# Retimed slot table in the few-tiles path: stage-one K and query transposes, start of the second stage, and tail of the FFN stage

A Trainium2 kernel in raw Bass, reviewed for correctness before it was run.

## The reference

~~~python
import numpy as np
import jax
import jax.numpy as jnp
def _softmax(x, axis=-1):
    return jax.nn.softmax(x, axis=axis)
def _gelu(x):
    return jax.nn.gelu(x, approximate=True)
def _silu(x):
    return jax.nn.silu(x)
def _sigmoid(x):
    return jax.nn.sigmoid(x)
def _layernorm(x, axis=-1, eps=1e-05):
    m = jnp.mean(x, axis=axis, keepdims=True)
    v = jnp.var(x, axis=axis, keepdims=True)
    return (x - m) / jnp.sqrt(v + eps)
def _scatter_add(tgt, idx, src, axis=0):
    return tgt.at[idx].add(src)
def _segment_sum(src, seg, n):
    return jax.ops.segment_sum(src, seg, n)
kernel_name = 'mk_perceiver_d1_seqx_r2_5fee95'
def setup_inputs(seed: int=0):
    np.random.seed(seed)
    _w = jnp.asarray
    def _rec_inputs():
        import jax
        import jax.numpy as jnp
        _rk = jax.random.key(seed)
        x = -0.0002928 + 1 * jax.random.normal(jax.random.fold_in(_rk, 1), (32, 64, 512), jnp.float32)
        _lenS = 64 - jax.random.randint(jax.random.fold_in(_rk, 7), (32,), 0, max(1, 64 // 4) + 1, jnp.int32)
        _lenS2 = 1601 - jax.random.randint(jax.random.fold_in(_rk, 8), (32,), 0, max(1, 1601 // 4) + 1, jnp.int32)
        _ctx_1024P = jax.random.normal(jax.random.fold_in(_rk, 11), (32, 16, 512), jnp.float32)
        _ctx_1024c = jax.random.dirichlet(jax.random.fold_in(_rk, 511), 0.3 * jnp.ones((16,), jnp.float32), (32, 1601))
        _ctx_1024t = jnp.einsum('bsk,bkd->bsd', _ctx_1024c, _ctx_1024P)
        _ctx_1024t = _ctx_1024t * jax.lax.rsqrt(jnp.mean(jnp.square(_ctx_1024t)) + 1e-12) * 0.953939
        ctx_1024 = 2.81802e-05 + 1.00001 * (_ctx_1024t + 0.3 * jax.random.normal(jax.random.fold_in(_rk, 611), (32, 1601, 512), jnp.float32))
        _validS = jnp.arange(64)[None, :] < _lenS[:, None]
        _validS2 = jnp.arange(1601)[None, :] < _lenS2[:, None]
        _causal = jnp.tril(jnp.ones((64, 64), dtype=bool))
        mask_BxS2_bk0 = jnp.logical_not(jnp.broadcast_to(_validS2[:, :], (32, 1601)))
        return (x, ctx_1024, mask_BxS2_bk0)
    x, ctx_1024, mask_BxS2_bk0 = _rec_inputs()
    def _L0_xattn_setup():
        import jax, jax.numpy as jnp
        import numpy as np
        NUM_HEADS, NUM_KV, HEAD_DIM, WIDTH = (4, 1, 128, 512)
        MASK_FILL = -2.3819763e+38
        def _apply_rope(x, positions, max_wavelength=10000.0):
            d = x.shape[-1]
            freq_exp = 2.0 / d * jnp.arange(d // 2, dtype=jnp.float32)
            timescale = max_wavelength ** freq_exp
            radians = positions[..., None].astype(jnp.float32) / timescale
            radians = radians[..., None, :]
            sin, cos = (jnp.sin(radians), jnp.cos(radians))
            x1, x2 = jnp.split(x, 2, axis=-1)
            out = jnp.concatenate([x1 * cos - x2 * sin, x2 * cos + x1 * sin], axis=-1)
            return out.astype(x.dtype)
        def _rmsnorm(x, scale):
            var = jnp.mean(jnp.square(x.astype(jnp.float32)), axis=-1, keepdims=True)
            normed = x * jax.lax.rsqrt(var + 1e-06)
            return (normed * (1 + scale)).astype(x.dtype)
        key = jax.random.key(seed)
        ks = jax.random.split(key, 7)
        B, T, S = (8, 256, 1024)
        return {'x': jax.random.normal(ks[0], (B, T, WIDTH), jnp.float32), 'mem_seq': jax.random.normal(ks[1], (B, S, WIDTH), jnp.float32), 'mem_mask': jax.random.randint(ks[2], (B, S), 0, 2).astype(bool), 'rms_scale': jax.random.normal(ks[3], (WIDTH,), jnp.float32) * 0.02, 'q_w': jax.random.normal(ks[4], (NUM_HEADS, WIDTH, HEAD_DIM), jnp.float32) / np.sqrt(WIDTH), 'kv_w': jax.random.normal(ks[5], (2, NUM_KV, WIDTH, HEAD_DIM), jnp.float32) / np.sqrt(WIDTH), 'out_w': jax.random.normal(ks[6], (NUM_HEADS, HEAD_DIM, WIDTH), jnp.float32) / np.sqrt(NUM_HEADS * HEAD_DIM)}
    _L0_xattn_all = _L0_xattn_setup()
    _L0_xattn_in = {k: v for k, v in _L0_xattn_all.items() if k in ('rms_scale', 'q_w', 'kv_w', 'out_w')}
    del _L0_xattn_all
    def _L0_attn_setup():
        import jax, jax.numpy as jnp
        import numpy as np
        D_MODEL = 512
        NUM_HEADS = 16
        D_K = D_MODEL // NUM_HEADS
        BATCH, SEQ = (2, 1024)
        key = jax.random.key(seed)
        k = jax.random.split(key, 5)
        std = np.sqrt(2.0 / (D_MODEL + D_MODEL)).astype(np.float32)
        return {'x': jax.random.normal(k[0], (BATCH, SEQ, D_MODEL), dtype=jnp.float32), 'WQ': jax.random.normal(k[1], (D_MODEL, D_MODEL), dtype=jnp.float32) * std, 'WK': jax.random.normal(k[2], (D_MODEL, D_MODEL), dtype=jnp.float32) * std, 'WV': jax.random.normal(k[3], (D_MODEL, D_MODEL), dtype=jnp.float32) * std, 'WO': jax.random.normal(k[4], (D_MODEL, D_MODEL), dtype=jnp.float32) * std}
    _L0_attn_all = _L0_attn_setup()
    _L0_attn_in = {k: v for k, v in _L0_attn_all.items() if k in ('WQ', 'WK', 'WV', 'WO')}
    del _L0_attn_all
    def _L0_ffn_setup():
        import jax, jax.numpy as jnp
        import numpy as np
        EPS = 1e-06
        LN_EPS = 1e-05
        def _absmean_core(W):
            gamma = jnp.mean(jnp.abs(W)) + EPS
            Ws = W / gamma
            Wq = jnp.sign(Ws) * jnp.minimum(jnp.round(jnp.abs(Ws)), 1.0)
            return (Wq, gamma)
        @jax.custom_vjp
        def absmean(W):
            return _absmean_core(W)[0]
        def _absmean_fwd(W):
            Wq, gamma = _absmean_core(W)
            return (Wq, gamma)
        def _absmean_bwd(gamma, g):
            return (g / gamma,)
        absmean.defvjp(_absmean_fwd, _absmean_bwd)
        def layernorm(x, w, b, eps=LN_EPS):
            mu = jnp.mean(x, axis=-1, keepdims=True)
            var = jnp.mean((x - mu) ** 2, axis=-1, keepdims=True)
            return (x - mu) * jax.lax.rsqrt(var + eps) * w + b
        key = jax.random.key(seed)
        k1, k2, k3 = jax.random.split(key, 3)
        d, h = (512, 2048)
        B, T = (8, 1024)
        return {'x': jax.random.normal(k1, (B, T, d), jnp.float32), 'W_fc': jax.random.normal(k2, (h, d), jnp.float32), 'ln_w': jnp.ones((h,), jnp.float32), 'ln_b': jnp.zeros((h,), jnp.float32), 'W_proj': jax.random.normal(k3, (d, h), jnp.float32)}
    _L0_ffn_all = _L0_ffn_setup()
    _L0_ffn_in = {k: v for k, v in _L0_ffn_all.items() if k in ('W_fc', 'ln_w', 'ln_b', 'W_proj')}
    del _L0_ffn_all
    return {'x': x, 'ctx_1024': ctx_1024, 'mask_BxS2_bk0': mask_BxS2_bk0, 'L0_xattn_rms_scale': _L0_xattn_in['rms_scale'], 'L0_xattn_q_w': _L0_xattn_in['q_w'], 'L0_xattn_kv_w': _L0_xattn_in['kv_w'], 'L0_xattn_out_w': _L0_xattn_in['out_w'], 'L0_attn_WQ': _L0_attn_in['WQ'], 'L0_attn_WK': _L0_attn_in['WK'], 'L0_attn_WV': _L0_attn_in['WV'], 'L0_attn_WO': _L0_attn_in['WO'], 'L0_ffn_W_fc': _L0_ffn_in['W_fc'], 'L0_ffn_ln_w': _L0_ffn_in['ln_w'], 'L0_ffn_ln_b': _L0_ffn_in['ln_b'], 'L0_ffn_W_proj': _L0_ffn_in['W_proj']}
def reference(x, ctx_1024, mask_BxS2_bk0, L0_xattn_rms_scale, L0_xattn_q_w, L0_xattn_kv_w, L0_xattn_out_w, L0_attn_WQ, L0_attn_WK, L0_attn_WV, L0_attn_WO, L0_ffn_W_fc, L0_ffn_ln_w, L0_ffn_ln_b, L0_ffn_W_proj):
    import jax
    import jax.numpy as jnp
    def _L0_xattn_ref(x, mem_seq, mem_mask, rms_scale, q_w, kv_w, out_w):
        import jax, jax.numpy as jnp
        import numpy as np
        NUM_HEADS, NUM_KV, HEAD_DIM, WIDTH = (4, 1, 128, 512)
        MASK_FILL = -2.3819763e+38
        def _apply_rope(x, positions, max_wavelength=10000.0):
            d = x.shape[-1]
            freq_exp = 2.0 / d * jnp.arange(d // 2, dtype=jnp.float32)
            timescale = max_wavelength ** freq_exp
            radians = positions[..., None].astype(jnp.float32) / timescale
            radians = radians[..., None, :]
            sin, cos = (jnp.sin(radians), jnp.cos(radians))
            x1, x2 = jnp.split(x, 2, axis=-1)
            out = jnp.concatenate([x1 * cos - x2 * sin, x2 * cos + x1 * sin], axis=-1)
            return out.astype(x.dtype)
        def _rmsnorm(x, scale):
            var = jnp.mean(jnp.square(x.astype(jnp.float32)), axis=-1, keepdims=True)
            normed = x * jax.lax.rsqrt(var + 1e-06)
            return (normed * (1 + scale)).astype(x.dtype)
        B, S, _ = mem_seq.shape
        T = x.shape[1]
        G = NUM_HEADS // NUM_KV
        xn = _rmsnorm(x, rms_scale)
        mn = _rmsnorm(mem_seq, rms_scale)
        q = jnp.einsum('BTD,NDH->BTNH', xn, q_w)
        kv = jnp.einsum('BSD,cKDH->cBSKH', mn, kv_w)
        k, v = (kv[0], kv[1])
        q_pos = jnp.broadcast_to(jnp.arange(S, T + S), (B, T))
        k_pos = jnp.broadcast_to(jnp.arange(S), (B, S))
        q = _apply_rope(q, q_pos) * HEAD_DIM ** (-0.5)
        k = _apply_rope(k, k_pos)
        q = q.reshape(B, T, NUM_KV, G, HEAD_DIM)
        logits = jnp.einsum('BTKGH,BSKH->BKGTS', q, k, preferred_element_type=jnp.float32)
        masked = jnp.where(mem_mask[:, None, None, None, :], logits, MASK_FILL)
        probs = jax.nn.softmax(masked, axis=-1).astype(x.dtype)
        enc = jnp.einsum('BKGTS,BSKH->BTKGH', probs, v).reshape(B, T, NUM_HEADS, HEAD_DIM)
        return jnp.einsum('BTNH,NHD->BTD', enc, out_w)
    def _L0_attn_ref(x, WQ, WK, WV, WO):
        import jax, jax.numpy as jnp
        import numpy as np
        D_MODEL = 512
        NUM_HEADS = 16
        D_K = D_MODEL // NUM_HEADS
        BATCH, SEQ = (2, 1024)
        B, S, E = x.shape
        mask = jnp.where(jnp.triu(jnp.ones((S, S), dtype=bool), k=1), -jnp.inf, 0.0).astype(x.dtype)
        def heads(W):
            return (x @ W).reshape(B, S, NUM_HEADS, D_K).transpose(0, 2, 1, 3)
        Q, K, V = (heads(WQ), heads(WK), heads(WV))
        score = jnp.einsum('bhqd,bhkd->bhqk', Q, K) / jnp.sqrt(jnp.asarray(D_K, x.dtype))
        score = score + mask
        score = score - jnp.max(score, axis=-1, keepdims=True)
        score = jnp.exp(score)
        score = score / jnp.sum(score, axis=-1, keepdims=True)
        out = jnp.einsum('bhqk,bhkd->bhqd', score, V)
        out = out.transpose(0, 2, 1, 3).reshape(B, S, E)
        return out @ WO
    def _L0_ffn_ref(x, W_fc, ln_w, ln_b, W_proj):
        import jax, jax.numpy as jnp
        import numpy as np
        EPS = 1e-06
        LN_EPS = 1e-05
        def _absmean_core(W):
            gamma = jnp.mean(jnp.abs(W)) + EPS
            Ws = W / gamma
            Wq = jnp.sign(Ws) * jnp.minimum(jnp.round(jnp.abs(Ws)), 1.0)
            return (Wq, gamma)
        @jax.custom_vjp
        def absmean(W):
            return _absmean_core(W)[0]
        def _absmean_fwd(W):
            Wq, gamma = _absmean_core(W)
            return (Wq, gamma)
        def _absmean_bwd(gamma, g):
            return (g / gamma,)
        absmean.defvjp(_absmean_fwd, _absmean_bwd)
        def layernorm(x, w, b, eps=LN_EPS):
            mu = jnp.mean(x, axis=-1, keepdims=True)
            var = jnp.mean((x - mu) ** 2, axis=-1, keepdims=True)
            return (x - mu) * jax.lax.rsqrt(var + eps) * w + b
        h = jnp.einsum('btd,hd->bth', x, absmean(W_fc))
        h = jax.nn.gelu(h, approximate=False)
        h = layernorm(h, ln_w, ln_b)
        return jnp.einsum('bth,dh->btd', h, absmean(W_proj))
    x = x + _L0_xattn_ref(_layernorm(x, axis=-1), ctx_1024, mask_BxS2_bk0, L0_xattn_rms_scale, L0_xattn_q_w, L0_xattn_kv_w, L0_xattn_out_w)
    x = x + _L0_attn_ref(_layernorm(x, axis=-1), L0_attn_WQ, L0_attn_WK, L0_attn_WV, L0_attn_WO)
    x = x + _L0_ffn_ref(_layernorm(x, axis=-1), L0_ffn_W_fc, L0_ffn_ln_w, L0_ffn_ln_b, L0_ffn_W_proj)
    return x
_drawn_inputs = setup_inputs
def setup_inputs(seed=0):
    import zlib
    import numpy as np
    out = dict(_drawn_inputs(seed))
    spreads = {'L0_ffn_ln_w': (1.0, 0.2), 'L0_ffn_ln_b': (0.0, 0.1)}
    factors = {'L0_xattn_rms_scale': 4.799}
    for name, (base, spread) in spreads.items():
        noise = np.random.default_rng([zlib.crc32(name.encode()), seed]).standard_normal(out[name].shape)
        drawn = base * np.exp(spread * noise) if base else spread * noise
        out[name] = jnp.asarray(drawn.astype(out[name].dtype))
    for name, factor in factors.items():
        out[name] = (out[name] * factor).astype(out[name].dtype)
    return out
~~~

## The kernel before

This version passed the check below.

Parts that the change does not touch are left out, as marked.

~~~python
from contextlib import ExitStack
import numpy as np
import concourse.bass as bass
from concourse import mybir
F32 = mybir.dt.float32
F32R = mybir.dt.float32r
BF = mybir.dt.bfloat16
F16 = mybir.dt.float16
I32 = mybir.dt.int32
U32 = mybir.dt.uint32
U8 = mybir.dt.uint8
ALU = mybir.AluOpType
ACT = mybir.ActivationFunctionType
AX = mybir.AxisListType
B, T, S, D = 32, 64, 1601, 512
NH, HD = 4, 128
NT = 13
LAST = S - 12 * 128
GT = [4, 4, 4, 1]
FT = 4
H2, DK = 16, 32
FF = 2048
FILL = -2.3819763e38
CAUSAL = -1.0e30
CONST, EARLY, LATE, OUTS = 2944, 98304, 84896, 26624
ARENA = CONST + EARLY + LATE + OUTS
# ... lines 27 to 63 left out
def plan_tiles(nc, handle, base, ident, t_id, bank, mask, tmask, kmask, places, seq, picked, onepath):
    QA, QB, QC = Queues(), Queues(), Queues()
# ... lines 66 to 81 left out
    P_ = lambda f: QA.op("pool", f, sem("p_pool"))
# ... lines 83 to 93 left out
    D_ = lambda f, waits=(): QB.op("dve", f, sem("p_dve"), waits)
# ... lines 95 to 131 left out
def few(nc, handle, bank, base, x1d, x2d, x, ctxd, mask, rms, qw, kvw, ow, WQ, WK, WV, WO, Wfc, lnw, lnb,
# ... lines 133 to 185 left out
    def split_lo(name, src, hi, lo, waits, when=None):
        return maybe("dve", lambda e: e.tensor_tensor(lo, src, hi.bitcast(F32), ALU.subtract),
                     sem(name + "_lo"), waits, when)
    def products(dst, terms, s, waits, first=True, last=True, check=False, when=None):
        n = len(terms)
        if when:
# ... lines 192 to 194 left out
        for i, (a, b) in enumerate(terms):
            f = lambda e, i=i, a=a, b=b: e.matmul(
                dst, a, b, start=(first and i == 0), stop=(last and i == n - 1),
                skip_group_check=check)
            t = op("pe", f, sem(s) if (s and i == n - 1) else None, waits if i == 0 else ())
        return t
    def three(ahi, alo, bhi, blo):
# ... lines 202 to 216 left out
    NG = 3
    XR = 3
# ... lines 219 to 222 left out
    KV = early(2, 4, 256)
# ... lines 224 to 248 left out
    NX, NKV, NM, NL, NP, NE = (0, 1), (2, 3), 4, 5, 6, 7
# ... lines 250 to 268 left out
    def fetch(b, t, f, s, waits):
        when = holds("sp", b, t)
        if not when:
            return op("sp", f, s, waits, 16)
        for w in waits:
# ... lines 274 to 312 left out
    def d(*k):
        return [] if any(isinstance(v, int) and v < 0 for v in k) else done[k]
    def stage_square(b, t):
        done["sq"] = maybe("act", lambda e: e.activation(
# ... lines 317 to 324 left out
    def stage_T(b, j):
# ... lines 326 to 331 left out
        th = split_hi("s_x", bk, hi, [tt, *d("kv", k - XR)], holds("act", b, j))
        def low():
            done["x", k] = [th, split_lo("s_x", bk, hi, lo, [th], holds("dve", b, j))]
        at(k - 2, 2.9, low)
        if j == FT - 1:
            cx_free[b] = [tt, done["ssq", b]]
# ... lines 338 to 357 left out
    def stage_rope(b):
        u = b % 2
        tk = done["kvs", b]
        K = KV[:, u, :, 0:128].rearrange("p t (a f) -> p t a f", a=2)
        V = KV[:, u, :, 128:256]
# ... lines 363 to 370 left out
        tb = op("dve", lambda e: e.tensor_tensor(o2[:, :, 1, :], K[:, :, 0, :], s_, ALU.mult),
                sem("s_k2"), [])
        def total():
            done["rope", b] = op("dve", lambda e: e.tensor_tensor(
                k1[:, u, :, :], k1[:, u, :, :], k2[:, u, :, :], ALU.add), sem("s_k3"), [ta, tb])
        at(b * FT + 4, 6.7, total)
        vh, vl = Vh[:, b % 4, :, :], Vl[:, b % 4, :, :]
        tv = op("pool", lambda e: e.tensor_scalar(vh, V, 1.0, 0.0, ALU.mult, ALU.add),
                sem("s_vh"), d("pv", b - 4))
        tw = op("pool", lambda e: e.tensor_tensor(vl, V, vh.bitcast(F32), ALU.subtract),
                sem("s_vl"), [tv])
        done["v", b] = [tv, tw]
        done["kvfree", b] = [ta, tb, tw]
    def stage_KT(b):
        dst = bank[NM][:, :].rearrange("p (t r) -> p t r", t=4)
        tt = transposes(dst, [k1[:, b % 2, t, :] for t in range(FT)], "s_ktT", [done["rope", b], *misc[0]])
        done["ktT", b] = [tt]
        th = split_hi("s_kt", bank[NM][:, :], KTh[:, b % 2, :], [tt, *d("lg", b - 2)])
        def low():
            misc[0] = [th, split_lo("s_kt", bank[NM][:, :], KTh[:, b % 2, :], KTl[:, b % 2, :], [th])]
            done["kt", b] = misc[0]
        at(b * FT + 7, 0.5, low)
    def stage_LG(b, t):
        i = b // 2
        qh = QTh[:, i % 2, b % 2, 2 * t:2 * t + 2, :].rearrange("p n t -> p (n t)")
        ql = QTl[:, i % 2, b % 2, 2 * t:2 * t + 2, :].rearrange("p n t -> p (n t)")
        tk = products(bank[NL][:, :], three(qh, ql, KTh[:, b % 2, :], KTl[:, b % 2, :]),
                      "s_lg", [*done["kt", b], *done["QT", i], *done.get("lgout", [])])
        done["lg", b] = [tk]
        to = op("dve", lambda e: e.tensor_tensor_reduce(
            Pm[:, b % 2, t, :], bank[NL][:, :], bias[:, b % 2, :], 1.0, -3.0e38, ALU.add, ALU.max,
            mx[:, b % 2, t:t + 1]), sem("s_lgo"), [tk, *done["bias", b], *d("ptT", b - 2), *d("nm", b - 2)])
        done["lgout"] = [to]
        done["lgo", b] = [to]
    def stage_exp(b, t):
        u = b % 2
        if t == 0:
            done["nm", b] = [op("dve", lambda e: e.tensor_scalar(nm[:, u, :], mx[:, u, :], -1.0, None, ALU.mult),
                                sem("s_nm"), [*done["lgo", b], *d("exp", b - 2)])]
        te = op("act", lambda e: e.activation(Pm[:, u, t, :], Pm[:, u, t, :], ACT.Exp, bias=nm[:, u, t:t + 1],
                                              accum_out=den[:, u, t:t + 1]),
                sem("s_exp"), [*done["nm", b], *d("rden", b - 2)])
        done["exp", b] = [te]
# ... lines 414 to 416 left out
    def stage_R(b):
        for t in range(2):
            tk = op("pe", lambda e, t=t: e.matmul(
                bank[NE][:, 256 + t * 128:384 + t * 128],
                rden[:, b % 2, t:t + 1].to_broadcast([128, 128]), ident[:, :],
                start=True, stop=True), sem("s_rb") if t else None, [*done["rden", b], *d("enc", b - 1)])
        done["rbT", b] = [tk]
        done["rb", b] = [op("act", lambda e: e.activation(rb[:, :], bank[NE][:, 256:512], ACT.Copy),
                            sem("s_rbs"), [tk, *d("enc", b - 1)])]
    def stage_PT(b, pr):
# ... lines 427 to 434 left out
        th = split_hi("s_pt", bank[NP][:, :], hi, [tt, *d("pv2", pair - 2)], when("act"))
        def low():
            done["pt", pair] = [th, split_lo("s_pt", bank[NP][:, :], hi, lo, [th], when("dve"))]
        at(b * FT + 14 + 2 * pr, 3.4, low)
    def stage_PV(b, pr):
        pair = b * 2 + pr
# ... lines 441 to 444 left out
        tk = products(bank[NE][:, 0:256], terms, "s_pv",
                      [*done["pt", pair], *done["v", b], *d("enc", b - 1), *done["rb", b]],
                      first=pr == 0, last=pr == 1, check=True, when=holds("pe", b, 2) if pr else None)
        done["pv2", pair] = [tk]
        if pr == 1:
# ... lines 450 to 457 left out
    def stage_O(i):
        terms = []
        for n in range(NH):
            terms += three(ETh[:, i % 2, n, :], ETl[:, i % 2, n, :], Woh[:, n, :], Wol[:, n, :])
        last = i == ni - 1
        k = take() if last else NM
        tk = products(bank[k][:, :], terms, "s_o",
                      [*done["et", 2 * i], *done["et", 2 * i + 1], *tw1["o"],
                       *(gfree[k] if last else misc[0])])
        done["o", i] = [tk]
        to = op("dve", lambda e: e.tensor_tensor(x1s[:, :], bank[k][:, :], xres[:, :], ALU.add),
                sem("s_x1"), [tk, done["xres", i], *d("x1st", i - 1)])
        done["x1", i] = [to]
        if last:
            give(k, [to])
        else:
            misc[0] = [to]
        def store():
            done["x1st", i] = [dma(x1d[i * 128:(i + 1) * 128, :], x1s[:, :], "s_x1st", [to])]
        if last:
            store()
        else:
# ... lines 480 to 496 left out
    def stage_Q1(i):
# ... lines 498 to 500 left out
        done["xqn", i] = [t3]
    def stage_Q1b(i):
        dst = bank[NM][:, :].rearrange("p (c r) -> p c r", c=4)
        tt = transposes(dst, [xqn[:, c * 128:(c + 1) * 128] for c in range(4)], "s_xqT",
# ... lines 505 to 508 left out
    def stage_Q2(i):
# ... lines 510 to 528 left out
        done["q2", i] = tc
    def stage_Q3(i):
        dst = bank[NM][:, :].rearrange("p (n r) -> p n r", n=4)
        tt = transposes(dst, [q1[:, n, :, :].rearrange("p a f -> p (a f)") for n in range(4)], "s_QTT",
# ... lines 533 to 564 left out
    t_Wkv = scaled_lo(wkv_t, Wkvh, Wkvl, [t_wkv, t_r1], t_kvh)
    stage_Q1b(0)
    side[0] = Q
    ahead = [(s, s.n) for s in sems.values()]
    def stage_WQ(c):
        tw1["q"] = scaled_lo(wq_t, WQh, WQl, [t_wq, t_r1], t_qh, [c])
    begun = [*begun, *(None if k.startswith("s_e_") else s.n for k, s in sems.items())]
    for c in range(4):
        at(-1 + c // 2, 4, lambda c=c: stage_WQ(c))
        at(5 + c, 9, lambda c=c: stage_Wo(c))
    at(3, 9, load_wo)
    at(-11, 2.65, first_masks)
    for b in range(nb):
        s0 = b * FT
        o = s0 - 10 if b > 2 else -11
        if b > 3:
            at(o, 1.4, lambda b=b: tile_count(b))
            at(s0 - 6, 0, lambda b=b: count_kept(b))
        at(o, 1.5 + b, lambda b=b: load_ctx(b))
        at(s0 - 6 if b > 2 else -11, 1.6 + b, lambda b=b: load_tab(b))
        at(s0 + 4, 1.7, lambda b=b: stage_mask(b))
        for j in range(FT):
            at(s0 - 5 + j, 0.3, lambda b=b, j=j: stage_square(b, j))
            at(s0 + j - 2, 1, lambda b=b, j=j: stage_T(b, j))
            at(s0 + j, 3, lambda b=b, j=j: stage_KV(b, j))
        at(s0 + 3, 6.6, lambda b=b: stage_rope(b))
        at(s0 + 6, 4, lambda b=b: stage_KT(b))
        for t in range(2):
            at(s0 + 9 + t, 5, lambda b=b, t=t: stage_LG(b, t))
            at(s0 + 10 + t, 6, lambda b=b, t=t: stage_exp(b, t))
            at(s0 + 14 + 2 * t, 2, lambda b=b, t=t: stage_PT(b, t))
            at(s0 + 15 + 2 * t, 7, lambda b=b, t=t: stage_PV(b, t))
        at(s0 + 14, 5, lambda b=b: stage_R(b))
        if b % 2:
            at(s0 + 21 if b + 1 < nb else s0 + 19, 8, lambda b=b: stage_O(b // 2))
        else:
            i = b // 2
            at(s0 + 19, 8, lambda i=i: load_res(i))
            if i:
                at(s0 - 12 if i > 1 else -11, 1.4 if i > 1 else 1.65, lambda i=i: load_xq(i))
                at(s0 - 7, 1.4, lambda i=i: stage_Q0(i))
            if i:
                at(s0 - 6, 8.1, lambda i=i: stage_Q1(i))
                at(s0 - 5, 8, lambda i=i: stage_Q1b(i))
            at(s0 - 3 if i else 1, 8, lambda i=i: stage_Q2(i))
            at(s0 - 1 if i else 3, 8, lambda i=i: stage_Q3(i))
    def run_slots():
        while sched:
            slot = min(sched)
            while sched[slot]:
                first = min(sched[slot], key=lambda v: (v[0], v[1]))
                sched[slot].remove(first)
                first[2]()
            del sched[slot]
    T0, B2 = FT * nb + 2, FT * nb + 24
    early = Region(CONST, CONST + EARLY)
    late = Region(CONST + EARLY, CONST + EARLY + LATE)
    outs = Region(CONST + EARLY + LATE, ARENA)
    Wh, Wl = [None] * 4, [None] * 4
    early.at = CONST + (nb - 2) % NG * 8192
    QT = early(2, 4, 256)
    early.at = CONST + (nb - 3) % NG * 8192
    KT = early(2, 4, 256)
    early.at = CONST + (nb - 1) % NG * 8192
    Vb = early(2, 2, 4, 2, 33)
    early.at = CONST + NG * 8192
    for i in range(3):
        Wh[i], Wl[i] = early(4, D, dt=F32R), early(4, D, dt=F32R)
    XT = [early(2, 4, 256, dt=F32R), early(2, 4, 256, dt=F32R)]
    xa, xn = early(2, D), early(2, D)
    Wh[3], Wl[3] = outs(4, D, dt=F32R), outs(4, D, dt=F32R)
    WO_raw = outs(4, D)
    sP = late(2, 8, 64)
    Vt = late(2, 2, 4, 64)
    late.at = CONST + EARLY + LATE - 256
    caush = late(64)
# ... lines 641 to 655 left out
    def d2(*k):
        return [] if any(isinstance(v, int) and v < 0 for v in k) else tok[k]
    t_on = op("pool", lambda e: e.memset(ones[:, :], 1.0), sem("s_on"))
    t_idb = op("dve", lambda e: e.tensor_copy(identb[:, :], ident[:, :]), sem("s_idb"), [t_id])
    def s2_start():
        G = nb - 1
# ... lines 662 to 670 left out
    def s2_x():
        tok["x"] = [*done["xqn", ni - 1], *done["Q", ni - 1]]
    def s2_late():
        tok["late"] = [*done["ptT", nb - 1], *done["o", ni - 1], *done["pv2", 2 * nb - 1], *done["pt", 2 * nb - 1],
                       *done["bias", nb - 1], *done["lgout"]]
# ... lines 676 to 812 left out
    def s2_PV(i):
        ks = take(), take()
        free = [t for k in ks for t in gfree[k]]
        for b in range(2):
            for c in range(4):
                for x in range(2):
                    ps = slice(64 * x, 64 * x + 64)
                    for s in range(2):
                        m = (b * 4 + c) * 33
                        tk = products(bank[ks[x]][64 * s:64 * s + 64, m:m + 33],
                                      [(PT2[ps, b, c * 128 + 64 * s:c * 128 + 64 * s + 64],
                                        Vb[ps, i % 2, b, c, s, :])],
                                      "a_pv", [*tok["pt", i, 0], *tok["pt", i, 1], *tok["v", i], *free], check=True)
        tok["pv", i] = [tk]
        en = en2[:, :].rearrange("p (c b x f) -> p x b c f", c=4, b=2, x=2)
# ... lines 828 to 859 left out
    def w_abs(n):
        ta = op("dve", lambda e: e.tensor_reduce(
            asum[:, n // 16, n % 16:n % 16 + 1], wn[:, n % 4, :], AX.X, ALU.add,
            apply_absolute_value=True), sem("f_as"), [t_wn[n]])
        wfree[n] = [ta]
        w_load(n + 4)
    def w_gamma():
        ta = op("dve", lambda e: e.tensor_reduce(asu1[:, :], asum[:, :, :], AX.X, ALU.add),
                sem("f_as"), wfree[31])
        k = take()
        tg = op("pe", lambda e: e.matmul(bank[k][:, 0:2], ones[:, :], asu1[:, :], start=True, stop=True),
                sem("f_g"), [ta, t_on, *gfree[k]])
        tg = op("dve", lambda e: e.tensor_scalar(gam[:, 0:2], bank[k][:, 0:2], 0.5 / (FF * D), 0.5e-6,
                                                 ALU.mult, ALU.add), sem("f_gm"), [tg])
# ... lines 874 to 907 left out
    for i in range(ni):
        s, u, v = B2 + 4 * i, i // 2, i % 2
        o = B2 + 8 * u - 14 + 2 * v if u > 1 else (T0 - 7 + 2 * v if u == 0 else T0 + 4 + 2 * v)
        at(o - 1, 0, lambda i=i: ln_load(i))
        at(o, 3.4, lambda i=i: ln_stats(i))
        at(o + (1 if u > 1 else 3), 4.3, lambda i=i: ln_apply(i))
        at(B2 + 8 * u - 11 + v if u > 1 else T0 + 10 * u, 5, lambda i=i: s2_T(i))
        at(s - 1 if u else T0 + 10 + v, 4.4, lambda i=i: s2_v(i))
        at(s, 1, lambda i=i: s2_scores(i))
# ... lines 917 to 919 left out
        at(s + 4, 0.5 if i < ni - 1 else 2.6, lambda i=i: s2_PV(i))
        at(s + 4, 0, lambda i=i: res_load(i))
        at(s + 4 if i < ni - 1 else s + 5, 5.5 if i < ni - 1 else 1.6, lambda i=i: s2_ET(i))
        at(s + 5 if 0 < i < ni - 1 else s + 7, 5.6, lambda i=i: s2_O(i))
    for u in range(ni // 2):
        for c in range(8):
            at(B2 + 8 * u - 9 + c if u > 1 else T0 + 2 + c + 10 * u, 4.1 if u > 1 else 0.7,
               lambda u=u, c=c: s2_qk(u, 1 - c // 4, c % 4))
    at(T0, 4.5, s2_start)
    at(T0 - 9, 0, s2_x)
    at(T0 - 10, 2, lambda: s2_wload(0))
    at(T0 - 6, 2, lambda: s2_wload(1))
    at(T0 - 5, 2, lambda: s2_wload(2))
    for c in range(4):
        at(T0 - 6 + c, 9, lambda c=c: s2_wsplit(0, lambda: d("Q", ni - 1), c))
        at(T0 + 1 + c, 9, lambda c=c: s2_wsplit(1, lambda: done["kv", FT * nb - 1], c))
        at(T0 + 5 + c, 9, lambda c=c: s2_wsplit(2, lambda: tok["early"], c))
        at(B2 + 5 + c // 2, 9, lambda c=c: s2_wsplit(3, lambda: tok["outs"], c))
    at(T0 + 5 + 3, 9.5, s2_ones)
    at(T0 + 6, 0, s2_lg)
    at(T0 + 6, 0.1, s2_caus)
    at(T0 + 20, 8.9, s2_late)
    at(B2 + 3, 8.7, s2_outs)
    at(B2 + 3, 8.8, lambda: s2_wload(3))
    for n in range(64):
        s = B2 - 2 + (n * (4 * ni - 38) // 32 if n < 32 else 4 * ni - 70 + n)
        if n < 4:
            at(B2 - 1, 0.5, lambda n=n: w_load(n))
        if n < 32:
            at(s + 3, 0.3, lambda n=n: w_abs(n))
        else:
            at(s + 3, 0.3, lambda n=n: w_quant(n))
            at(s + 4, 4.5, lambda n=n: w_T(n))
    B3 = B2 + 4 * ni
    H0 = B3 - 6
    NF = FF // 128
    XFh = late(2, 4, D, dt=F16)
    Gh, Gl = late(3, D, dt=F16), late(3, D, dt=F16)
    smu, svar, srs, snm, ssq = late(4), late(4), late(4), late(4), late(4)
    outs.at = CONST + EARLY + LATE + 16384
    XFl = outs(2, 4, D, dt=F16)
    r = Region(CONST + 24576, CONST + 90112)
    lrest = r(2, NF)
    lwb, sel, wsum, sums = r(NF, 6, dt=F16), r(2, 128), r(D), r(2, D)
    acc, sq3, Po = r(2, 2, D), r(2, D), r(4, D)
    xr3, xo3 = r(4, D), r(4, D)
    ng = ni // 4
    last = NF * ng - 1
    def s3_params():
        for dst, src in ((lwp, lnw), (lbp, lnb)):
            tok["lwb"] = op("sp", lambda e, dst=dst, src=src: e.dma_start(
                dst[:, :], src.rearrange("(f p) -> p f", p=128), allow_slow_non_contiguous=True), sem("s_ln"), (), 16)
    def s3_scale():
        D_ = lambda f, w: op("dve", f, sem("f_dv"), w)
        for z, src in enumerate((lwp, lbp)):
            t = D_(lambda e, z=z, src=src: e.tensor_reduce(mabs[:, z:z + 1], src[:, :], AX.X, ALU.max,
                                                           apply_absolute_value=True), [tok["lwb"]])
        k = take()
        tk = op("pe", lambda e: e.transpose(bank[k][0:2, 0:128], mabs[:, :], ident[:, :]), sem("f_p"), [t, t_id, *gfree[k]])
        t = D_(lambda e: e.tensor_reduce(mrow[0:2, 0:1], bank[k][0:2, 0:128], AX.X, ALU.max), [tk])
        t = D_(lambda e: e.tensor_scalar(mrow[0:2, 1:2], mrow[0:2, 0:1], 1.0 / 64, 1.0e-30, ALU.mult, ALU.max), [t])
        t = D_(lambda e: e.tensor_scalar(mdiag[0:2, :], ident[0:2, 0:2], mrow[0:2, 1:2], None, ALU.mult), [t])
        tk = op("pe", lambda e: e.matmul(bank[k][:, 256:258], ones[0:2, :], mdiag[0:2, :], start=True, stop=True),
                sem("f_p"), [t, t_on])
        t = D_(lambda e: e.tensor_copy(isc[:, :], bank[k][:, 256:258]), [tk])
        give(k, [t])
# ... lines 986 to 1011 left out
    def s3_h(q):
# ... lines 1013 to 1027 left out
        if f == 0:
            ts = op("act", lambda e: e.activation(acc[:, v, 1, :], gp, ACT.Square), sem("f_gelu"),
                    [tg, *tok["free"], *d2("stat", g - 2)])
            tok["acc2", g] = [ts]
        else:
            ts = op("act", lambda e: e.activation(sq3[:, z, :], gp, ACT.Square), sem("f_gelu"),
                    [tg, *tok["free"], *tok.get(("sqr", z), [])])
            if q == last:
                tok["acc2", g] = [ts, *tok["acc2", g]]
            else:
                tp = op("pool", lambda e: e.tensor_tensor(acc[:, v, 1, :], acc[:, v, 1, :], sq3[:, z, :], ALU.add),
                        sem("f_acc2"), [ts, *tok["acc2", g]])
                tok["acc2", g] = tok["sqr", z] = [tp]
        if q == last:
            s3_sum(g, gp, [ts, th])
        tl = op("dve", lambda e: e.scalar_tensor_tensor(
# ... lines 1044 to 1046 left out
        if f == 0:
            tok["acc", g] = [op("dve", lambda e: e.tensor_copy(acc[:, v, 0, :], gp), sem("f_dv"),
                                [ts, th, *tok["free"], *d2("stat", g - 2)])]
        elif q < last:
            s3_sum(g, gp, [ts, th])
        give(k, [tl, *tok["acc", g]])
    def s3_sum(g, gp, waits):
        a = acc[:, g % 2, 0, :]
        tok["acc", g] = [op("dve", lambda e: e.tensor_tensor(a, gp, a, ALU.add), sem("f_dv"), [*waits, *tok["acc", g]])]
    def s3_p(q, tiles=range(4)):
        g, f = q // NF, q % NF
        if f == 0:
            tok["kp", g] = [take() for t in range(4)]
        kp, y = tok["kp", g], q % 3
        for t in tiles:
            for v, G in enumerate((Gh, Gl)):
                fn = lambda e, t=t, v=v, G=G: e.matmul(
                    bank[kp[t]][:, :], G[:, y, t * 128:(t + 1) * 128], WPb[:, f, :],
                    start=(f == 0 and v == 0), stop=(f == NF - 1 and v == 1))
                w = [*(gfree[kp[t]] if f == 0 else ()), *tok["wb", 1], *tok["G", q]]
                tk = op("pe", fn, sem("f_p") if v else None, w if v == 0 else ())
            tok["pt3", g, t] = [tk]
        tok["p", q] = [tk]
        if f == NF - 1 and g < ng - 1:
            for t in range(4):
                if t % 2:
                    te = op("dve", lambda e, t=t: e.tensor_copy(Po[:, t, :], bank[kp[t]][:, :]), sem("f_dv"),
                            [*tok["pt3", g, t], *d2("fin", g - 1, t)])
                else:
                    te = op("act", lambda e, t=t: e.activation(Po[:, t, :], bank[kp[t]][:, :], ACT.Copy), sem("f_gelu"),
                            [*tok["pt3", g, t], *d2("fin", g - 1, t)])
                tok["po", g, t] = te
                give(kp[t], [te])
    def s3_plast():
        for t in (2, 3):
            s3_p(last - 1, [t])
        for t in range(4):
            s3_p(last, [t])
    def s3_stat(g):
        v, k = g % 2, take()
        w = [*tok["acc", g], *tok["acc2", g], *gfree[k], t_on]
        for t in range(4):
            for z in range(2):
                rows = slice(t * 128, (t + 1) * 128)
                parts = [acc[:, v, z, rows]] + ([sq3[:, last % 2, rows]] if z and g == ng - 1 else [])
                for n, a in enumerate(parts):
                    tk = op("pe", lambda e, t=t, z=z, a=a, n=n, m=len(parts) - 1: e.matmul(
                        bank[k][:, z * 4 + t:z * 4 + t + 1], a, ones[:, 0:1], start=n == 0, stop=n == m,
                        skip_group_check=True), sem("f_p") if t == 3 and z and n == len(parts) - 1 else None,
                        w if t + z == 0 else ())
        tok["stat", g] = [tk]
        D_ = lambda f, w: op("dve", f, sem("f_dv"), w)
        free = [t for j in range(4) for t in d2("fin", g - 1, j)]
        t1 = D_(lambda e: e.tensor_scalar(smu[:, :], bank[k][:, 0:4], 1.0 / FF, None, ALU.mult), [tk, *free])
        t2 = D_(lambda e: e.tensor_tensor(ssq[:, :], smu[:, :], smu[:, :], ALU.mult), [t1])
        t3 = D_(lambda e: e.scalar_tensor_tensor(svar[:, :], bank[k][:, 4:8], 1.0 / FF, ssq[:, :], ALU.mult, ALU.subtract),
                [t2])
        give(k, [t3])
        t3 = D_(lambda e: e.tensor_scalar(svar[:, :], svar[:, :], 0.0, None, ALU.max), [t3])
        t4 = inv_sqrt("f_r3", srs[:, :], ssq[:, :], svar[:, :], 1.0, 1e-5, [t3])
        t5 = D_(lambda e: e.scalar_tensor_tensor(snm[:, :], smu[:, :], -1.0, srs[:, :], ALU.mult, ALU.mult), [t4])
        t6 = D_(lambda e: e.tensor_scalar(srs[:, :], srs[:, :], isc[:, 0:1], None, ALU.mult), [t5])
        tok["nm3", g] = [t5, t6]
    def s3_rows():
        for z in range(2):
            src = lsc[:, z, :]
            t = op("dve", lambda e, z=z, src=src: e.tensor_copy(lwb[:, :, z], src), sem("f_dv"),
                   [tok["lsc"], *tok["free"]])
            for y in range(2):
                dst = lrest[:, z, :]
                t = op("dve", lambda e, z=z, y=y, src=src, dst=dst: e.tensor_tensor(dst, src, lwb[:, :, 2 * y + z], ALU.subtract),
# ... lines 1118 to 1127 left out
    def s3_wsum(f):
# ... lines 1129 to 1131 left out
        tk = op("pe", lambda e: e.matmul(bank[k][0:6, :], lwb[:, f, :], WPb[:, f, :], start=f == 0, stop=f == NF - 1),
                sem("f_p"), [*tok["wb", 1], *tok["rows"], *(gfree[k] if f == 0 else ())])
        if f == NF - 1:
            tok["wsum"] = op("act", lambda e: e.activation(wsum[0:6, :], bank[k][0:6, :], ACT.Copy), sem("f_gelu"), [tk])
            give(k, [tok["wsum"]])
    def s3_wrow():
        for z in range(2):
            k = take()
            tk = op("pe", lambda e, z=z, k=k: e.matmul(bank[k][:, :], sel[0:6, z, :], wsum[0:6, :], start=True, stop=True),
                    sem("f_p"), [tok["wsum"], *tok["rows"], *gfree[k]])
            ts = op("act", lambda e, z=z, k=k: e.activation(sums[:, z, :], bank[k][:, :], ACT.Copy, scale=isc[:, z:z + 1]),
                    sem("f_gelu"), [tk])
# ... lines 1144 to 1158 left out
    def s3_fin(i):
        g, j = i // 4, i % 4
        if g == ng - 1 and j in (1, 2):
            tb = tok["mid", j]
        else:
# ... lines 1164 to 1174 left out
        tok["st3", i] = [dma(outf[i * 128:(i + 1) * 128, :], xo3[:, j, :], f"s_cx1{j}", [tf])]
    at(B2, 0, s3_params)
    for i in range(ni):
        g, j = i // 4, i % 4
        s = H0 + 16 * (g - 1) + 3 + 3 * j if g else H0 - 9 + 2 * j
        at(s - 3, 0, lambda i=i: ln_load(ni + i))
        at(s - 2, 1.55, lambda i=i: ln_stats(ni + i))
        at(s - 1, 1.45, lambda i=i: s3_turn(ni + i))
        at(s - 1, 1.55, lambda i=i: s3_apply(ni + i))
        at(s, 5.2, lambda i=i: s3_T(i))
        at(H0 + 16 * g + 9 + j, 0, lambda i=i: s3_res(i))
        at(H0 + 16 * g + (13 if g else 17) + j, 4, lambda i=i: s3_base(i))
        if g < ng - 1:
            at(H0 + 16 * g + 18 + j, 4, lambda i=i: s3_fin(i))
        else:
            at(H0 + 16 * g + 18, 3 + 0.1 * j, lambda j=j: s3_mid(j) if j in (1, 2) else None)
            at(H0 + 16 * g + 18, 4 + 0.1 * (0, 2, 3, 1)[j], lambda i=i: s3_fin(i))
    for q in range(NF * ng):
        at(H0 + q, 1.5, lambda q=q: s3_h(q))
        if q < last - 1:
            at(H0 + q + 2, 2.5, lambda q=q: s3_p(q))
    at(H0 + last + 2, 2.5, s3_plast)
    at(H0 + last + 2, 2.1, lambda: s3_p(last - 1, [0, 1]))
    for g in range(ng):
        at(H0 + 16 * g + 16 + 1, 2.2, lambda g=g: s3_stat(g))
    at(B2 + 4, 4.6, s3_scale)
    at(H0 - 1, 4.6, s3_free)
    at(H0 + 4, 4.5, s3_rows)
    for f in range(NF):
        at(H0 + 8 + f // 2, 2.6, lambda f=f: s3_wsum(f))
    at(H0 + 17, 2.4, s3_wrow)
    run_slots()
    op("sp", lambda e: None, None, snapshot())
    return Q, (Q0, Q1), steps, [t_rows, *ahead], begun
def every(nc, handle, bank, base, x1d, x2d, x, ctxd, mask, rms, qw, kvw, ow, WQ, WK, WV, WO, Wfc, lnw, lnb,
          Wproj, cosk, sink, cosq, sinq, identd, causald, out, nb=B):
    ni = nb // 2
    xf = x.rearrange("b t d -> (b t) d")
    outf = out.rearrange("b t d -> (b t) d")
    sems = {}
    def sem(name):
        if name not in sems:
            sems[name] = Sem(*handle(name))
        return sems[name]
    Q = Queues()
    class Region:
        count = 0
# ... lines 1222 to 1234 left out
    def transposes(dst, srcs, s, waits, rows=128):
        for i, a in enumerate(srcs):
            w = waits if i == 0 else ()
            f = lambda e, i=i, a=a: e.transpose(dst[:, i, :], a, ident[0:rows, 0:rows])
            t = op("pe", f, sem(s) if i == len(srcs) - 1 else None, w)
        return t
    def split(name, src, hi, lo, w_hi, w_lo=()):
# ... lines 1242 to 1245 left out
    def split_lo(name, src, hi, lo, waits):
        return op("dve", lambda e: e.tensor_tensor(lo, src, hi.bitcast(F32), ALU.subtract),
                  sem(name + "_lo"), waits)
    def products(dst, terms, s, waits, first=True, last=True, check=False):
        n = len(terms)
        for i, (a, b) in enumerate(terms):
            f = lambda e, i=i, a=a, b=b: e.matmul(
                dst, a, b, start=(first and i == 0), stop=(last and i == n - 1),
                skip_group_check=check)
            t = op("pe", f, sem(s) if (s and i == n - 1) else None, waits if i == 0 else ())
        return t
    def three(ahi, alo, bhi, blo):
# ... lines 1258 to 1271 left out
    NG = 3
    XR = 3
# ... lines 1274 to 1277 left out
    KV = early(2, 4, 256)
# ... lines 1279 to 1300 left out
    NX, NKV, NM, NL, NP, NE = (0, 1), (2, 3), 4, 5, 6, 7
# ... lines 1302 to 1308 left out
    t_rms = op("sp", lambda e: e.dma_start(rms1[:, :], rms.rearrange("(c p) -> p c", p=128),
                                        allow_slow_non_contiguous=True), sem("s_rms"), (), 16)
    t_cx = {}
    cx_free = {}
    def load_ctx(b, g):
        G = b * 4 + g
# ... lines 1315 to 1367 left out
    def stage_square(b, g, t):
        G = b * 4 + g
        R = rows(4 * g + t)
# ... lines 1371 to 1380 left out
    def stage_T(b, j):
# ... lines 1382 to 1387 left out
        th = split_hi("s_x", bk, hi, [tt, *d("kv", k - XR)])
        def low():
            done["x", k] = [th, split_lo("s_x", bk, hi, lo, [th])]
        at(k - 2, 2.9, low)
        if j % 4 == GT[j // 4] - 1:
            cx_free[G] = [tt, done["ssq", G]]
    def stage_KV(b, j):
# ... lines 1395 to 1402 left out
        if j % 2 == 1 or j == 12:
            outs = []
            for jj in ([j - 1, j] if j < 12 else [j]):
                R = rows(jj)
                g, t = jj // 4, jj % 4
                G = b * 4 + g
# ... lines 1409 to 1416 left out
    def stage_rope(b, g):
# ... lines 1418 to 1420 left out
        K = KV[0:R, u, 0:n, 0:128].rearrange("p t (a f) -> p t a f", a=2)
        V = KV[0:R, u, 0:n, 128:256]
# ... lines 1423 to 1446 left out
    def stage_KT(b, g):
# ... lines 1448 to 1452 left out
        N = n * 128 if R == 128 else R
        th = split_hi("s_kt", bank[NM][:, 0:N], KTh[:, G % 2, 0:N], [tt, *d("lg", G - 2), *t_kt0])
        def low():
            misc[0] = [th, split_lo("s_kt", bank[NM][:, 0:N], KTh[:, G % 2, 0:N],
                                    KTl[:, G % 2, 0:N], [th])]
            done["kt", G] = misc[0]
        at(b * NT + 4 * g + n - 1 + 4, 0.5, low)
    def stage_LG(b, g, t):
        G, n, R = b * 4 + g, GT[g], rows(4 * g)
        i = b // 2
        N = n * 128 if R == 128 else R
# ... lines 1464 to 1505 left out
    def stage_PT(b, j):
        R = rows(j)
# ... lines 1508 to 1514 left out
        if j % 2 == 1 or j == 12:
            N = h + 256
            hi, lo = PTh[0:R, pair % 2, 0:N], PTl[0:R, pair % 2, 0:N]
            th = split_hi("s_pt", bank[NP][0:R, 0:N], hi, [tt, *d("pv2", pair - 2)])
            def low():
                done["pt", pair] = [th, split_lo("s_pt", bank[NP][0:R, 0:N], hi, lo, [th])]
            at(b * NT + 21 + j, 3.4, low)
# ... lines 1522 to 1575 left out
    def stage_Q1(i):
# ... lines 1577 to 1579 left out
        done["xqn", i] = [t3]
    def stage_Q1b(i):
        dst = bank[NM][:, :].rearrange("p (c r) -> p c r", c=4)
        tt = transposes(dst, [xqn[:, c * 128:(c + 1) * 128] for c in range(4)], "s_xqT",
# ... lines 1584 to 1587 left out
    def stage_Q2(i):
# ... lines 1589 to 1607 left out
        done["q2", i] = tc
    def stage_Q3(i):
        dst = bank[NM][:, :].rearrange("p (n r) -> p n r", n=4)
        tt = transposes(dst, [q1[:, n, :, :].rearrange("p a f -> p (a f)") for n in range(4)], "s_QTT",
# ... lines 1612 to 1624 left out
    for b in range(nb):
# ... lines 1626 to 1632 left out
        for g in range(4):
            G = b * 4 + g
# ... lines 1635 to 1683 left out
    QT = early(2, 4, 256)
    early.at = CONST + (4 * nb - 3) % NG * 8192
    KT = early(2, 4, 256)
# ... lines 1687 to 1692 left out
    XT = [early(2, 4, 256, dt=F32R), early(2, 4, 256, dt=F32R)]
# ... lines 1694 to 1714 left out
    def s2_start():
        G = 4 * nb - 1
# ... lines 1717 to 1724 left out
    def s2_x():
        tok["x"] = [*done["xqn", ni - 1], *done["Q", ni - 1]]
    def s2_late():
        tok["late"] = [*done["ptT", nb - 1], *done["pv2", 7 * nb - 1], *done["pt", 7 * nb - 1],
                       done["bias", nb - 1], *done["lgout"]]
# ... lines 1730 to 2000 left out
    WF, WP = (Region(CONST + o, CONST + o + 32768) for o in (24576, 57344))
    WF, WP = WF(4, FF, dt=F32R), WP(16, D, dt=F32R)
# ... lines 2003 to 2006 left out
    GT_ = [r(2, D, dt=F32R), r(2, D, dt=F32R)]
    lw, lb = r(FF), r(FF)
    XF = [late(2, 4, 128, dt=F32R), late(2, 4, 128, dt=F32R)]
# ... lines 2010 to 2062 left out
    def s3_T(i, n):
# ... lines 2064 to 2070 left out
        tok["gT", i] = [tt]
    def s3_p(i, n):
        if n == 0:
            tok["ko", i] = bank_o()
# ... lines 2075 to 2107 left out
def program(nc, x, ctxd, mask, rms, qw, kvw, ow, WQ, WK, WV, WO, Wfc, lnw, lnb, Wproj,
            cosk, sink, cosq, sinq, identd, causald, ktab, seq, out):
    es = ExitStack()
    with es:
        x1d = nc.dram_tensor("x1_scratch", (B * T, D), F32, kind="Internal").ap()
        x2d = nc.dram_tensor("x2_scratch", (B * T, D), F32, kind="Internal").ap()
        tmask = nc.dram_tensor("tile_mask", (B, NT + 1, 128), U8, kind="Internal").ap()
        kmask = nc.dram_tensor("kept_mask", (B, FT * 128), U8, kind="Internal").ap()
        places = nc.dram_tensor("tile_rows", (B, FT), I32, kind="Internal").ap()
        handles = []
        def semaphores(skip, begun=()):
            taken = [skip]
            def handle(name):
# ... lines 2121 to 2123 left out
                while taken[0] > len(handles):
                    handles.append(es.enter_context(nc.semaphore(f"sem{len(handles) + 1}")))
                return handles[taken[0] - 1], begun[taken[0] - 1] if taken[0] <= len(begun) else 0
            return handle
        bank = [es.enter_context(nc.psum_tensor(f"bank{i}", [128, 512], F32)) for i in range(8)]
# ... lines 2129 to 2182 left out
_INS = ['x', 'ctx_1024', 'mask_BxS2_bk0', 'L0_xattn_rms_scale', 'L0_xattn_q_w', 'L0_xattn_kv_w',
        'L0_xattn_out_w', 'L0_attn_WQ', 'L0_attn_WK', 'L0_attn_WV', 'L0_attn_WO', 'L0_ffn_W_fc',
        'L0_ffn_ln_w', 'L0_ffn_ln_b', 'L0_ffn_W_proj']
_CONSTS = ['cosk', 'sink', 'cosq', 'sinq', 'ident', 'causal', 'ktab', 'seq']
def kernel(**inputs):
# ... lines 2188 to 2192 left out
    for name in _INS + _CONSTS:
        a = np.ascontiguousarray(inputs[name] if name in _INS else consts[name])
        arrays[f"in_{name}_dram"] = a
        args.append(nc.dram_tensor(f"in_{name}_dram", a.shape, mybir.dt.from_np(a.dtype),
                                   kind="ExternalInput").ap())
    args.append(nc.dram_tensor("out_0_dram", (B, T, D), F32, kind="ExternalOutput").ap())
# ... lines 2199 to 2202 left out
~~~

## The change

The edit moves work in the static slot table to close idle gaps. K transposes run one slot later except for the last batch, and the query transposes move to places where their operands should already be ready. The second stage starts seven slots earlier, with `s2_late` moved by the same amount, and `s3_scale` leaves the crowded start of that stage. At the tail, the statistics matmuls start with the squared sums, and the last two projection steps run bank by bank so that each output tile finishes sooner.

~~~diff
--- before.py
+++ after.py
@@ -388,9 +388,9 @@
         th = split_hi("s_kt", bank[NM][:, :], KTh[:, b % 2, :], [tt, *d("lg", b - 2)])
         def low():
             misc[0] = [th, split_lo("s_kt", bank[NM][:, :], KTh[:, b % 2, :], KTl[:, b % 2, :], [th])]
             done["kt", b] = misc[0]
-        at(b * FT + 7, 0.5, low)
+        at(b * FT + (8 if b + 1 < nb else 7), 0.5, low)
     def stage_LG(b, t):
         i = b // 2
         qh = QTh[:, i % 2, b % 2, 2 * t:2 * t + 2, :].rearrange("p n t -> p (n t)")
         ql = QTl[:, i % 2, b % 2, 2 * t:2 * t + 2, :].rearrange("p n t -> p (n t)")
@@ -587,9 +587,9 @@
             at(s0 - 5 + j, 0.3, lambda b=b, j=j: stage_square(b, j))
             at(s0 + j - 2, 1, lambda b=b, j=j: stage_T(b, j))
             at(s0 + j, 3, lambda b=b, j=j: stage_KV(b, j))
         at(s0 + 3, 6.6, lambda b=b: stage_rope(b))
-        at(s0 + 6, 4, lambda b=b: stage_KT(b))
+        at(s0 + (7 if b + 1 < nb else 6), 4, lambda b=b: stage_KT(b))
         for t in range(2):
             at(s0 + 9 + t, 5, lambda b=b, t=t: stage_LG(b, t))
             at(s0 + 10 + t, 6, lambda b=b, t=t: stage_exp(b, t))
             at(s0 + 14 + 2 * t, 2, lambda b=b, t=t: stage_PT(b, t))
@@ -604,20 +604,20 @@
                 at(s0 - 12 if i > 1 else -11, 1.4 if i > 1 else 1.65, lambda i=i: load_xq(i))
                 at(s0 - 7, 1.4, lambda i=i: stage_Q0(i))
             if i:
                 at(s0 - 6, 8.1, lambda i=i: stage_Q1(i))
-                at(s0 - 5, 8, lambda i=i: stage_Q1b(i))
+                at(s0 - 4, 1, lambda i=i: stage_Q1b(i))
             at(s0 - 3 if i else 1, 8, lambda i=i: stage_Q2(i))
-            at(s0 - 1 if i else 3, 8, lambda i=i: stage_Q3(i))
+            at(s0 if i else 3, 2, lambda i=i: stage_Q3(i))
     def run_slots():
         while sched:
             slot = min(sched)
             while sched[slot]:
                 first = min(sched[slot], key=lambda v: (v[0], v[1]))
                 sched[slot].remove(first)
                 first[2]()
             del sched[slot]
-    T0, B2 = FT * nb + 2, FT * nb + 24
+    T0, B2 = FT * nb + 2, FT * nb + 17
     early = Region(CONST, CONST + EARLY)
     late = Region(CONST + EARLY, CONST + EARLY + LATE)
     outs = Region(CONST + EARLY + LATE, ARENA)
     Wh, Wl = [None] * 4, [None] * 4
@@ -937,9 +937,9 @@
         at(B2 + 5 + c // 2, 9, lambda c=c: s2_wsplit(3, lambda: tok["outs"], c))
     at(T0 + 5 + 3, 9.5, s2_ones)
     at(T0 + 6, 0, s2_lg)
     at(T0 + 6, 0.1, s2_caus)
-    at(T0 + 20, 8.9, s2_late)
+    at(T0 + 13, 8.9, s2_late)
     at(B2 + 3, 8.7, s2_outs)
     at(B2 + 3, 8.8, lambda: s2_wload(3))
     for n in range(64):
         s = B2 - 2 + (n * (4 * ni - 38) // 32 if n < 32 else 4 * ni - 70 + n)
@@ -1077,24 +1077,23 @@
                             [*tok["pt3", g, t], *d2("fin", g - 1, t)])
                 tok["po", g, t] = te
                 give(kp[t], [te])
     def s3_plast():
-        for t in (2, 3):
-            s3_p(last - 1, [t])
         for t in range(4):
-            s3_p(last, [t])
+            for q in (last - 1, last):
+                s3_p(q, [t])
     def s3_stat(g):
         v, k = g % 2, take()
-        w = [*tok["acc", g], *tok["acc2", g], *gfree[k], t_on]
-        for t in range(4):
-            for z in range(2):
+        w = {1: [*tok["acc2", g], *gfree[k], t_on], 0: tok["acc", g]}
+        for z in (1, 0):
+            for t in range(4):
                 rows = slice(t * 128, (t + 1) * 128)
                 parts = [acc[:, v, z, rows]] + ([sq3[:, last % 2, rows]] if z and g == ng - 1 else [])
                 for n, a in enumerate(parts):
                     tk = op("pe", lambda e, t=t, z=z, a=a, n=n, m=len(parts) - 1: e.matmul(
                         bank[k][:, z * 4 + t:z * 4 + t + 1], a, ones[:, 0:1], start=n == 0, stop=n == m,
-                        skip_group_check=True), sem("f_p") if t == 3 and z and n == len(parts) - 1 else None,
-                        w if t + z == 0 else ())
+                        skip_group_check=True), sem("f_p") if t == 3 and not z else None,
+                        w[z] if t + n == 0 else ())
         tok["stat", g] = [tk]
         D_ = lambda f, w: op("dve", f, sem("f_dv"), w)
         free = [t for j in range(4) for t in d2("fin", g - 1, j)]
         t1 = D_(lambda e: e.tensor_scalar(smu[:, :], bank[k][:, 0:4], 1.0 / FF, None, ALU.mult), [tk, *free])
@@ -1193,12 +1192,11 @@
         at(H0 + q, 1.5, lambda q=q: s3_h(q))
         if q < last - 1:
             at(H0 + q + 2, 2.5, lambda q=q: s3_p(q))
     at(H0 + last + 2, 2.5, s3_plast)
-    at(H0 + last + 2, 2.1, lambda: s3_p(last - 1, [0, 1]))
     for g in range(ng):
         at(H0 + 16 * g + 16 + 1, 2.2, lambda g=g: s3_stat(g))
-    at(B2 + 4, 4.6, s3_scale)
+    at(B2 + 30, 4.6, s3_scale)
     at(H0 - 1, 4.6, s3_free)
     at(H0 + 4, 4.5, s3_rows)
     for f in range(NF):
         at(H0 + 8 + f // 2, 2.6, lambda f=f: s3_wsum(f))
~~~

## The check

The check is the build for the chip, then a run in the instruction-level simulator with its race detector on. The run must end, and the outputs must be finite and agree with the reference within bounds. The ways it can end:

A. it passes
B. a data race: two accesses to the same memory (SBUF, PSUM or DRAM) that nothing orders, a PSUM bank conflict among them
C. a semaphore race: a wait that different increments can meet, or an increment or clear that is not ordered with a wait and can change what the wait sees
D. deadlock or hang: instructions wait on each other for ever, whether the build finds the cycle, the simulator stops, or the run times out
E. NaN or inf turns up in an output or on the way
F. wrong values: finite, but they differ from the reference by more than the check allows
G. a read of memory that was never written or still holds another tile's data, or an access out of bounds
H. the build refuses the kernel: no space, an operand or instruction that the hardware rules do not allow, or a check of the builder such as low-precision accumulation
I. the chip stops the program with an error

## The review, before the run

Each wait names a token of an operation already emitted. The risks are therefore a stage emitted before its token exists, a stale token, or an empty bank list.

**Bank NM and `misc[0]` (least trusted).** `stage_KT` does not refresh `misc[0]`; its deferred `low` does. Any NM user emitted between the two would take a stale token.
- For b+1 < nb the window is now (4b+7, 4) to (4b+8, 0.5).
- `stage_Q1b(i)` is at (8i-4, 1). The nearest `low` is KT(2i-3)'s at (8i-4, 0.5), which comes first.
- `stage_Q3(i)` is at (8i, 2). KT(2i-2)'s `low` is at (8i, 0.5), which also comes first.
- `stage_Q2(i)` at (8i-3, 8) and a non-last `stage_O(i)` at (8i+25, 8) fall in slots congruent to 1 mod 4, outside every window.
- The last batch keeps (4nb+2, 4) to (4nb+3, 0.5). `stage_O(ni-3)` at (4nb+1, 8) precedes it and `stage_O(ni-2)` at (4nb+9, 8) follows it. The last `stage_O` uses `take()`.
- At the start the order is Q2(0) at 1, Q3(0) at 3, Q1b(1) at 4, Q2(1) at 5, KT(0) at 7, Q3(1) at 8.

**Consumers of the moved stages.** `stage_LG` at 4b+9 reads `done["kt", b]`, set at 4b+8, and `done["QT", i]`, set at 8i. `d("lg", b - 2)` was set by 4b+2. k1 is double-buffered and the next rope on the same half is at 4b+11. `s2_x` at 4nb-7 still follows Q1b, Q2 and Q3 of the last pair. Q3(ni-1) and `s2_wload(0)` now share (4nb-8, 2). The tie goes to the second key; if that is registration order, Q3 runs first.

**Second stage, seven slots earlier.** `s2_late` at (4nb+15, 8.9) needs `done["o", ni-1]`, and the last `stage_O` is at (4nb+15, 8). That is tight but ordered. The remaining tokens it collects come from earlier slots. The first visible B2-relative work is `w_load` at B2-1 = 4nb+16, so `s2_late` keeps its old distance, B2-2. `s2_outs` at B2+3 = 4nb+20 follows the last store, which is emitted inside `stage_O`.

Work timed from T0 does not move:
- `s2_qk` for u=1 now covers B2-3 to B2+4, and scores(2) is at B2+8.
- Steady spacing would put it at B2-1 to B2+6, so the overlap with scores(0) and scores(1) is one that later pairs already have.
- `ln_load(4)` at B2+1 = T0+16 follows `ln_apply(3)` at T0+9.
- `s2_T(4)` at B2+5 rewrites XT[0] after `s2_v(1)` at T0+11.

Banks come from `take()`, and an empty list would stop the build. The overlap resembles the steady state, so this risk is small. The hidden score and transpose stages prevent an exact count.

**`s3_scale` at B2+30.** Its input `tok["lwb"]` is set at B2. The visible readers of `isc` and `lsc` are `s3_rows`, `s3_stat` and `s3_wrow`, all after H0 = B2+58. `w_T` at 4.5 takes a bank just before it in the same slot.

**`s3_stat`.** `w[z] if t + n == 0` puts the acc2, bank and ones waits on the first z=1 matmul and the acc wait on the first z=0 matmul. Exactly one increment fires, at t=3, z=0, where `parts` has one entry, and it is the last matmul on PE. The two-part columns of the last group run start then accumulate with nothing between. The Trainium skill's PSUM page says a start flag clears written bits and not data, so finished columns survive later starts.

**`s3_plast`.** Each bank still receives last-1 before last. `stop` is on f=15, v=1. `tok["pt3", g, t]` ends on the final product, and both `tok["G", q]` are set by H0+last. The separate slot for tiles 0 and 1 is removed, so nothing accumulates twice.

Shapes, dtypes and arithmetic are unchanged. Waits only look backward in emission order, so no cycle appears.

Chances: A 88%, B 4%, C 1%, D 1%, E 0.5%, F 1.5%, G 1%, H 2.5%, I 0.5%.

Forecast: A

## The result

The version passed the check. It also gave the right result on a Trainium2 chip.

## An earlier try

An earlier version of this change failed with a data race:

~~~text
PsumBankConflict: PSUM bank conflict (core 0): Activation READ(bank4) and the earlier PE WRITE(bank4) both use PSUM bank 4, partitions 0-31, and nothing orders them: the earlier instruction is PE instruction #259 and engine Activation is only synchronized with PE instructions through #255. Two engines may not access one 2048-byte PSUM bank within the same 32-partition quadrant at the same time, reads included and whether or not their bytes overlap (here partitions 0-127 on PE and 0-127 on Activation): the bank is one single-ported RAM per partition and the hardware does not arbitrate. On trn2 the NEFF runs to completion and NRT reports TRAINIUM_NC_ERROR_TYPE_PSUM_COLLISION (NRT_EXEC_COMPLETED_WITH_ERR, code 1004), a colliding read can return corrupted data and a colliding Activation or DVE write is mostly dropped; measured for every pairing of a PE write, an Activation read or write and a DVE read or write in one block, clean across quadrants and across banks. Order the two with a semaphore wait, or put them on different banks. (neuron-cc's scheduler fences such pairs, in a pass concourse does not run; Tile serializes the accesses to each PSUM bank.)
[cut]
~~~

From that version to this one:

~~~diff
--- before.py
+++ after.py
@@ -599,19 +599,19 @@
             at(s0 + 21 if b + 1 < nb else s0 + 19, 8, lambda b=b: stage_O(b // 2))
         else:
             i = b // 2
             at(s0 + 19, 8, lambda i=i: load_res(i))
             if i:
                 at(s0 - 12 if i > 1 else -11, 1.4 if i > 1 else 1.65, lambda i=i: load_xq(i))
                 at(s0 - 7, 1.4, lambda i=i: stage_Q0(i))
             if i:
                 at(s0 - 6, 8.1, lambda i=i: stage_Q1(i))
-                at(s0 - 5, 8, lambda i=i: stage_Q1b(i))
+                at(s0 - 4, 1, lambda i=i: stage_Q1b(i))
             at(s0 - 3 if i else 1, 8, lambda i=i: stage_Q2(i))
             at(s0 if i else 3, 2, lambda i=i: stage_Q3(i))
     def run_slots():
         while sched:
             slot = min(sched)
             while sched[slot]:
                 first = min(sched[slot], key=lambda v: (v[0], v[1]))
                 sched[slot].remove(first)
                 first[2]()
~~~

## Which parts matter

Each of these was run through the same check:

- the change without its part at lines 392 to 392 (from `at(b * FT + 7, 0.5, low)`) of the kernel before: passed the check
- the change without its part at lines 591 to 591 (from `at(s0 + 6, 4, lambda b=b: stage_KT(b))`) of the kernel before: passed the check

## Why

**Bank NM and `misc[0]`.** The constants `NX, NKV, NM, NL, NP, NE = (0, 1), (2, 3), 4, 5, 6, 7` make NM bank 4. `stage_KT` has the PE transpose into this bank. The bank is then read twice, by `split_hi` and by the `split_lo` inside `low`. In `stage_KT`, only `low` runs `misc[0] = [th, split_lo(...)]`. A stage emitted between `stage_KT` and its `low` that waits on `misc[0]` therefore waits for older readers, not for these two.

With both halves of the KT move, the window for b+1 < nb runs from (4b+7, 4) to (4b+8, 0.5). For b = 2i-3 that is (8i-5, 4) to (8i-4, 0.5). The final code places `stage_Q1b(i)` at `s0 - 4, 1`, which is (8i-4, 1), just after `low`. It places `stage_Q3(i)` at `s0, 2`, which is (8i, 2), after the `low` of KT(2i-2) at (8i, 0.5). The visible users left, among them the non-last `stage_O` at (8i+25, 8), fall outside the windows.

**The earlier try decides this point.** It left Q1b at (8i-5, 8), inside the window; the first such trip is i = 2, slot 11, with KT(1). The check reported an Activation read of bank 4 that nothing ordered against a PE write of bank 4. The one line that moves Q1b is the whole difference from that version to this one, and this one passes. The message names engines and the bank, not stages. That the read is KT's `split_hi` and the write Q1b's transposes is inferred. It fits the gap between #255 and #259, because Q1b emits four transposes, and no visible PE stage sits between KT(1) and Q1b(2) in slot 11. Q1b's wait list is among the lines left out.

**The two runs with a part left out.**
- Without the move of `low`, KT runs at (4b+7, 4) and its `low` is registered at (4b+7, 0.5). `run_slots` takes the minimum again after each call, so `low` is emitted at once and the window has no length.
- Without the move of KT, the window widens to (4b+6, 4) to (4b+8, 0.5). The other visible NM users, at slots 0 mod 4 after 0.5 and at 1 mod 4, and Q3(0) at slot 3 before the first window, still miss it.

Both passed, so neither move is needed for correctness, and the new places of Q1b and Q3 suit all three windows. Leaving Q3 at (8i-1, 8) would put it inside KT(2i-2)'s window; this was not run.

**`s3_stat`.** The loops now run z = 1 first. `w[z] if t + n == 0` gives the first matmul of each half its own waits. Keeping the old `t + z == 0` with the new `w[z]` would have dropped the waits on `acc2`, the free bank and `t_on` (not run). The single increment moved to `t == 3 and not z`, now the last matmul, so DVE reads the bank after every write. Keeping the old `t == 3 and z` condition would have signalled before the z = 0 columns were written (not run).

**`s3_plast`.** Each bank still gets `last - 1` before `last`. The call for tiles 0 and 1 at 2.1 was removed when the new loop came in. Keeping both would have added those products twice (not run).

**Second stage.** `s2_late` at (4nb+15, 8.9) follows the last `stage_O` at (4nb+15, 8), which sets `done["o", ni-1]`. A slot earlier, that token would not exist (not run).

**Not settled.** The new `B2`, the move of `s3_scale` and the tail changes passed only as part of the whole. The bank lists around `take()` and several second-stage bodies are not printed.

## On a chip

This version also gave the right result on a Trainium2 chip, so nothing is left open for that run. In general a simulator pass does not reproduce the chip's timing; here the race detector reported no unordered accesses to bank 4, so for this bank the pass does not rest on timing (the wait list of Q1b itself is not printed). The Trainium skill's page "PSUM — Partial Sum Buffer" says that colliding reads can return wrong data near the edge of an overlap even without the error.

## The review in hindsight

The forecast was right. The step that decided it was treating the gap between `stage_KT` and its `low` as a window in which `misc[0]` is stale, and then placing every visible NM user against it with slot numbers. "`stage_Q1b(i)` is at (8i-4, 1). The nearest `low` is KT(2i-3)'s at (8i-4, 0.5), which comes first" is the ordering that the earlier try lacked. Naming this bank as the least trusted place matched the only failure on record.

The check of `s3_stat`, with the waits split per half and one increment on the last matmul, holds against the printed code. So does the placing of `s2_late` 0.9 after the last `stage_O` in the same slot. The review left the tie at (4nb-8, 2) conditional on the meaning of the second key, which the printed code does not show; the pass does not say which order was used.

It did not work out that the two halves of the KT move could stand alone, but its window method gives that result directly.

## What to carry to other kernels

When a bank's free token is refreshed by a deferred step, the stretch of emission order from the write to that step is a window: another user of the bank emitted inside it that waits on this token gets a stale one. After moving either end, list every user of the bank and compare slot and priority numbers, because the earlier try failed with one stage inside the window and passed once that stage moved behind it. When loops that issue waits and increments are reordered, check that the waits sit on the first instruction that needs them and that the increment sits on the last one issued.
